# A change to a kernel

A Trainium2 kernel in Tile for eight cores. Each change is traced through the code before it is run; then its result is given, and at the end why.

## The inputs

From the reference program:

~~~python
kernel_name = 'mk_adaln_d1_jaxref_r8_544310'
~~~

The reference program's inputs, by name, type and shape, before any split over the cores:

~~~text
L0_attn_hidden_states: bfloat16 [8, 512, 128]
L0_attn_ln1_g: bfloat16 [128]
L0_attn_ln1_b: bfloat16 [128]
L0_attn_ln2_g: bfloat16 [128]
L0_attn_ln2_b: bfloat16 [128]
L0_attn_q_U: bfloat16 [128, 16, 48]
L0_attn_q_V: bfloat16 [16, 48, 8]
L0_attn_q_b: bfloat16 [16, 8]
L0_attn_k_U: bfloat16 [128, 16, 48]
L0_attn_k_V: bfloat16 [16, 48, 8]
L0_attn_k_b: bfloat16 [16, 8]
L0_attn_v_U: bfloat16 [128, 16, 48]
L0_attn_v_V: bfloat16 [16, 48, 8]
L0_attn_v_b: bfloat16 [16, 8]
L0_attn_out_U: bfloat16 [128, 96]
L0_attn_out_V: bfloat16 [96, 128]
L0_attn_out_b: bfloat16 [128]
L0_attn_fc1_U: bfloat16 [128, 64]
L0_attn_fc1_V: bfloat16 [64, 512]
L0_attn_fc1_b: bfloat16 [512]
L0_attn_fc2_U: bfloat16 [512, 64]
L0_attn_fc2_V: bfloat16 [64, 128]
L0_attn_fc2_b: bfloat16 [128]
L0_ffn_norm_weight: bfloat16 [128]
L0_ffn_router_w: bfloat16 [8, 128]
L0_ffn_sw1: bfloat16 [128, 512]
L0_ffn_sb1: bfloat16 [512]
L0_ffn_sw2: bfloat16 [512, 128]
L0_ffn_sb2: bfloat16 [128]
L0_ffn_ew1: bfloat16 [8, 128, 512]
L0_ffn_eb1: bfloat16 [8, 512]
L0_ffn_ew2: bfloat16 [8, 512, 128]
L0_ffn_eb2: bfloat16 [8, 128]
L0_c: bfloat16 [8, 128]
L0_wmod: bfloat16 [128, 768]
~~~

## The kernel

This version passes the check below.

~~~python
import contextlib
from concourse import mybir, bass
F = mybir.dt.float32
B = mybir.dt.bfloat16
R = mybir.dt.float32r
I32 = mybir.dt.int32
A = mybir.ActivationFunctionType
OP = mybir.AluOpType
AX = mybir.AxisListType
CORES = ("core_a", "core_b", "hbm")
NEG = -1.0e30
P = 128
NT = 4
def input_shard_spec():
    return {
        "L0_attn_hidden_states": (CORES, None, None),
        "L0_c": (CORES, None),
    }
def kernel(tc, ins, outs):
    nc = tc.nc
    g = lambda n: ins["L0_" + n]
    with (
        tc.sbuf_pool(name="per", bufs=1) as per,
        tc.sbuf_pool(name="wk", bufs=2) as wk,
        contextlib.ExitStack() as stack,
    ):
        ps0 = tc.psum_pool(name="ps0", bufs=2)
        ps = ps0.__enter__()
        dma = [nc.sync, nc.scalar, nc.gpsimd]
        def T(shape, dt, name):
            return per.tile(shape, dt, name=name)
        ccol = T([P, 1], B, "ccol")
        nc.scalar.dma_start(out=ccol[:], in_=g("c").rearrange("a p -> p a"))
        wmod = T([P, 768], B, "wmod")
        nc.scalar.dma_start(out=wmod[:], in_=g("wmod")[:, :])
        nc.scalar.preload_act_table_set("natural_log_exp_and_others")
        x_bf = T([P, NT, P], B, "x_bf")
        nc.sync.dma_start(out=x_bf[:], in_=g("attn_hidden_states")[0].rearrange("(n p) d -> p n d", p=P))
        U = {}
        V = {}
        for w in "kqv":
            U[w] = T([P, 768], B, "U" + w)
            V[w] = T([P, 6, 8], B, "V" + w)
        ldU = lambda w, e: e.dma_start(out=U[w][:], in_=g("attn_%s_U" % w).rearrange("d h r -> d (h r)"))
        ldV = lambda w, e: e.dma_start(out=V[w][:], in_=g("attn_%s_V" % w).rearrange("h r e -> (h r) e").rearrange("(p j) e -> p j e", j=6))
        ldU("k", nc.sync)
        ldV("k", nc.sync)
        ldU("q", nc.sync)
        ldV("q", nc.sync)
        prmA = T([4, P], B, "prmA")
        for r0, nm in ((0, "attn_k_b"), (1, "attn_q_b")):
            nc.sync.dma_start(out=prmA[r0:r0 + 1, :], in_=g(nm)[:, :].rearrange("h e -> (h e)").rearrange("(a p) -> a p", p=P))
        nc.sync.dma_start(out=prmA[2:3, :], in_=g("attn_ln1_g").rearrange("(a p) -> a p", p=P))
        nc.sync.dma_start(out=prmA[3:4, :], in_=g("attn_ln1_b").rearrange("(a p) -> a p", p=P))
        ldU("v", nc.sync)
        ldV("v", nc.sync)
        outU = T([P, 96], B, "outU")
        nc.sync.dma_start(out=outU[:], in_=g("attn_out_U")[:, :])
        outV = T([96, P], B, "outV")
        nc.sync.dma_start(out=outV[:], in_=g("attn_out_V")[:, :])
        prm = T([64, P], B, "prm")
        r = 0
        rows = {}
        for nm, n in (("attn_v_b", 1), ("attn_ln2_g", 1), ("attn_ln2_b", 1), ("attn_fc1_b", 4), ("ffn_norm_weight", 1),
                      ("ffn_sb1", 4), ("ffn_eb1", 32), ("ffn_router_w", 8)):
            ap = g(nm)
            src = ap[:, :] if len(ap.shape) == 2 else ap
            if len(ap.shape) == 1:
                src = ap.rearrange("(a p) -> a p", p=P)
            elif nm == "ffn_eb1":
                src = ap.rearrange("e (c p) -> (e c) p", p=P)
            elif nm == "attn_v_b":
                src = ap[:, :].rearrange("h e -> (h e)").rearrange("(a p) -> a p", p=P)
            nc.sync.dma_start(out=prm[r:r + n, :], in_=src)
            rows[nm] = r
            r += n
        nrows = r
        brow = T([1, 2, P], B, "brow")
        nc.sync.dma_start(out=brow[:, 0, :], in_=g("attn_out_b").rearrange("(a p) -> a p", a=1))
        nc.sync.dma_start(out=brow[:, 1, :], in_=g("attn_fc2_b").rearrange("(a p) -> a p", a=1))
        f1U = T([P, 64], B, "f1U")
        nc.sync.dma_start(out=f1U[:], in_=g("attn_fc1_U")[:, :])
        f1V = T([64, 512], B, "f1V")
        nc.sync.dma_start(out=f1V[:], in_=g("attn_fc1_V")[:, :])
        f2U = T([P, 4, 64], B, "f2U")
        nc.sync.dma_start(out=f2U[:], in_=g("attn_fc2_U").rearrange("(c p) r -> p c r", p=P))
        f2V = T([64, P], B, "f2V")
        nc.sync.dma_start(out=f2V[:], in_=g("attn_fc2_V")[:, :])
        eb2 = T([9, P], B, "eb2")
        nc.sync.dma_start(out=eb2[0:8, :], in_=g("ffn_eb2")[:, :])
        nc.sync.dma_start(out=eb2[8:9, :], in_=g("ffn_sb2").rearrange("(a p) -> a p", a=1))
        w1 = T([P, 9, 512], B, "w1")
        w2 = T([P, 9, 4, P], B, "w2")
        onesb = T([P, P], B, "onesb")
        nc.vector.memset(onesb[:], 1.0)
        zer = T([P, 512], B, "zer")
        nc.vector.memset(zer[:], 0.0)
        ident = T([P, P], B, "ident")
        nc.gpsimd.affine_select(out=ident[:], in_=onesb[:], compare_op=OP.is_equal, fill=0.0, base=0,
                                pattern=[[-1, P]], channel_multiplier=1)
        hm0 = T([P, 16], B, "hm0")
        hmask = T([P, 16], B, "hmask")
        nc.gpsimd.affine_select(out=hm0[:], in_=onesb[:, 0:16], compare_op=OP.is_ge, fill=0.0, base=0,
                                pattern=[[-8, 16]], channel_multiplier=1)
        nc.gpsimd.affine_select(out=hmask[:], in_=hm0[:], compare_op=OP.is_ge, fill=0.0, base=7,
                                pattern=[[8, 16]], channel_multiplier=-1)
        mA = T([P, P], B, "mA")
        nc.gpsimd.affine_select(out=mA[:], in_=zer[:, 0:P], compare_op=OP.is_ge, fill=NEG, base=0,
                                pattern=[[-1, P]], channel_multiplier=1)
        epsc = T([P, 1], F, "epsc")
        nc.vector.memset(epsc[:], 1e-5)
        kmask = T([P, 4], F, "kmask")
        nc.vector.tensor_reduce(kmask[:], hmask[:].rearrange("p (j hh) -> p hh j", j=4), axis=AX.X, op=OP.add)
        identR = T([P, P], R, "identR")
        nc.vector.tensor_copy(identR[:], ident[:])
        Va = T([P, NT, 16, 9], B, "Va")
        comb = T([P, NT, 9], F, "comb")
        nhalf = T([P, 4], F, "nhalf")
        st = {}
        def act_rsqrt(out, var, n, tag):
            lv = wk.tile([P, n], F, name="lv" + tag)
            nc.scalar.activation(lv[:], var, A.Ln, bias=epsc[:])
            st["exp"] = nc.scalar.activation(out, lv[:], A.Exp, scale=-0.5)
        def pool_rsqrt(out, var, eps, n, tag):
            v = wk.tile([P, n], F, name="prs" + tag)
            nc.gpsimd.tensor_scalar(v[:], var, eps, None, op0=OP.add)
            return nc.gpsimd.tensor_tensor(out, v[:], nhalf[:, 0:n], op=OP.pow)
        ca = wk.tile([P, 1], F, name="ca")
        nc.vector.scalar_tensor_tensor(ca[:], ccol[:], -1.0, ccol[:], op0=OP.mult, op1=OP.max)
        ce = wk.tile([P, 1], F, name="ce")
        nc.scalar.activation(ce[:], ca[:], A.Exp, scale=-1.0)
        cn = wk.tile([P, 1], F, name="cn")
        nc.vector.scalar_tensor_tensor(cn[:], ccol[:], 0.0, ce[:], op0=OP.is_ge, op1=OP.max)
        cd = wk.tile([P, 1], F, name="cd")
        nc.vector.tensor_scalar(cd[:], ce[:], 1.0, None, op0=OP.add)
        nc.vector.tensor_mul(cn[:], cn[:], ccol[:])
        nc.vector.reciprocal(cd[:], cd[:])
        nc.vector.tensor_mul(cn[:], cn[:], cd[:])
        csil = T([P, P], B, "csil")
        nc.vector.tensor_scalar(csil[:], onesb[:], cn[:], None, op0=OP.mult)
        mod = T([P, 6, P], F, "mod")
        warm_ps = ps.tile([P, 512], F, name="dmy", bufs=1)
        def warm(n):
            for _ in range(n):
                nc.tensor.matmul(warm_ps[:], lhsT=onesb[:], rhs=zer[:], start=True, stop=True)
        pe_pro = tc.manual_schedule(engines={mybir.EngineType.PE})
        pe_pro.__enter__()
        warm(5)
        ups = {}
        def fold_t(w):
            ups[w] = ps.tile([P, 768], B, name="ex")
            for j in range(6):
                nc.tensor.transpose(ups[w][:, j * P:(j + 1) * P], U[w][:].rearrange("d (p j) -> d j p", j=6)[:, j, :], ident[:])
        fold_t("k")
        mps = ps.tile([P, 512], F, name="acc")
        nc.tensor.matmul(mps[:, 0:256], lhsT=csil[:], rhs=wmod[:, 0:256], start=True, stop=True)
        fold_t("q")
        warm(3)
        scA = T([P, P], F, "scA")
        nc.vector.tensor_scalar(scA[:], mps[:, P:2 * P], 1.0, None, op0=OP.add)
        nc.scalar.copy(mod[:, 0, :], mps[:, 0:P])
        def stats(src_of, n, tag):
            st = wk.tile([P, n, 6], F, name="st" + tag)
            mv = wk.tile([P, n, 2], F, name="mv" + tag)
            for i in range(n):
                nc.vector.bn_stats(st[:, i, :], src_of(i))
            for i in range(n):
                nc.vector.bn_aggr(mv[:, i, :], st[:, i, :])
            return mv
        bc = lambda t, n=NT: t.unsqueeze(1).to_broadcast([P, n, P])
        mv = stats(lambda i: x_bf[:, i, :], NT, "x")
        rs = wk.tile([P, NT], F, name="rsx")
        act_rsqrt(rs[:], mv[:, :, 1], NT, "x")
        h = T([P, NT, P], F, "h")
        xn = T([P, NT, P], F, "xn")
        n1 = T([P, NT, P], R, "n1")
        for i in range(NT):
            nc.vector.scalar_tensor_tensor(xn[:, i, :], x_bf[:, i, :], mv[:, i, 0:1], scA[:], op0=OP.subtract, op1=OP.mult)
        for i in range(NT):
            nc.vector.scalar_tensor_tensor(h[:, i, :], xn[:, i, :], rs[:, i:i + 1], mod[:, 0, :], op0=OP.mult, op1=OP.add)
        mv = stats(lambda i: h[:, i, :], NT, "h")
        rs = wk.tile([P, NT], F, name="rsh")
        act_rsqrt(rs[:], mv[:, :, 1], NT, "h")
        nmr = wk.tile([P, NT], F, name="nmrh")
        nc.vector.scalar_tensor_tensor(nmr[:], mv[:, :, 0], -1.0, rs[:], op0=OP.mult, op1=OP.mult)
        for i in range(NT):
            if i % 2:
                nc.scalar.activation(n1[:, i, :], h[:, i, :], A.Identity, bias=nmr[:, i:i + 1], scale=rs[:, i:i + 1])
            else:
                nc.vector.tensor_scalar(n1[:, i, :], h[:, i, :], mv[:, i, 0:1], rs[:, i:i + 1], op0=OP.subtract, op1=OP.mult)
        ISQ = 1.0 / (8.0 ** 0.5)
        Wfv = T([P, P], R, "Wfv")
        vbd = {}
        Wf = {}
        for w in "kqv":
            vbd[w] = T([P, 6, 16, 8], B, "vbd" + w)
            nc.gpsimd.tensor_tensor(vbd[w][:], V[w][:].unsqueeze(2).to_broadcast([P, 6, 16, 8]),
                                    hmask[:].unsqueeze(1).unsqueeze(3).to_broadcast([P, 6, 16, 8]), op=OP.mult)
        nc.gpsimd.memset(Va[:, :, :, 8:9], 1.0)
        nc.gpsimd.memset(comb[:], 1.0)
        nc.gpsimd.memset(nhalf[:], -0.5)
        def fold(w):
            vb = vbd[w]
            ut = T([P, 768], B, "ut" + w)
            nc.scalar.copy(ut[:], ups[w][:])
            wps = ps.tile([P, 512], F, name="mx")
            for j in range(6):
                nc.tensor.matmul(wps[:, 0:P], lhsT=ut[:, j * P:(j + 1) * P], rhs=vb[:, j, :, :].rearrange("p h e -> p (h e)"),
                                 start=(j == 0), stop=(j == 5))
            Wf[w] = Wfv if w == "v" else T([P, P], R, "Wf" + w)
            nc.scalar.activation(Wf[w][:], wps[:, 0:P], A.Copy, scale=ISQ if w == "q" else 1.0)
        fold("k")
        fold("q")
        cpa = ps.tile([P, 512], B, name="pv", bufs=1)
        nc.tensor.transpose(cpa[:, 0:4], prmA[:], ident[0:4, 0:4])
        colA = T([P, 4], F, "colA")
        nc.vector.tensor_copy(colA[:], cpa[:, 0:4])
        qbs = T([P, 1], F, "qbs")
        nc.vector.tensor_scalar(qbs[:], colA[:, 1:2], ISQ, None, op0=OP.mult)
        kbm = T([P, 4], F, "kbm")
        nc.vector.tensor_scalar(kbm[:], kmask[:], colA[:, 0:1], None, op0=OP.mult)
        warm(6)
        fold_t("v")
        x1T = T([P, 512], R, "x1T")
        xps = [ps.tile([P, 512], F, name="acc") for _ in range(2)]
        for i in (2, 3, 0, 1):
            nc.tensor.matmul(xps[i // 2][:, (i % 2) * P:(i % 2 + 1) * P], lhsT=n1[:, i, :], rhs=identR[:], start=True, stop=True)
        nc.vector.tensor_scalar(x1T[:, 256:512], xps[1][:, 0:256], colA[:, 2:3], colA[:, 3:4], op0=OP.mult, op1=OP.add)
        nc.scalar.activation(x1T[:, 0:256], xps[0][:, 0:256], A.Identity, bias=colA[:, 3:4], scale=colA[:, 2:3])
        warm(2)
        fold("v")
        warm(1)
        pe_pro.__exit__(None, None, None)
        ps0.__exit__(None, None, None)
        psA = stack.enter_context(tc.psum_pool(name="psA", bufs=1, reuse_waits="tile"))
        psB_cm = tc.psum_pool(name="psB", bufs=1, reuse_waits="tile")
        psB = psB_cm.__enter__()
        def ext(dt=F, w=512):
            return psA.tile([P, w], dt, name="oth", bufs=1)
        def sct():
            return psB.tile([P, 2, 512], F, name="sc", bufs=3)
        QT = T([P, 512], R, "QT")
        KT = T([P, 4, 512], R, "KT")
        kps = sct()
        nc.tensor.matmul(kps[:, 0, :], lhsT=Wf["k"][:], rhs=x1T[:], start=True, stop=True)
        qps = sct()
        nc.tensor.matmul(qps[:, 0, :], lhsT=Wf["q"][:], rhs=x1T[:], start=True, stop=True)
        nc.scalar.activation(KT[:, 0, :], kps[:, 0, :], A.Identity, bias=kbm[:, 0:1], scale=kmask[:, 0:1])
        nc.vector.tensor_scalar(QT[:, 256:512], qps[:, 0, 256:512], qbs[:], None, op0=OP.add)
        KF = T([P, 512], F, "KF")
        nc.vector.tensor_scalar(KF[:], kps[:, 0, :], colA[:, 0:1], None, op0=OP.add)
        for hh in range(1, 4):
            nc.gpsimd.tensor_scalar(KT[:, hh, :], KF[:], kmask[:, hh:hh + 1], None, op0=OP.mult)
        nc.gpsimd.dma_start(out=w1[:, 8, :], in_=g("ffn_sw1")[:, :])
        nc.gpsimd.dma_start(out=w2[:, 8, :, :], in_=g("ffn_sw2").rearrange("(c p) o -> p c o", p=P))
        for e2 in range(4):
            nc.gpsimd.dma_start(out=w1[:, 2 * e2:2 * e2 + 2, :], in_=g("ffn_ew1")[2 * e2:2 * e2 + 2].rearrange("e d h -> d e h"))
            nc.gpsimd.dma_start(out=w2[:, 2 * e2:2 * e2 + 2, :, :], in_=g("ffn_ew2")[2 * e2:2 * e2 + 2].rearrange("e (c p) o -> p e c o", p=P))
        nc.vector.tensor_scalar(QT[:, 0:256], qps[:, 0, 0:256], qbs[:], None, op0=OP.add)
        def make_v():
            vps = ext()
            for i in range(NT):
                nc.tensor.matmul(vps[:, i * P:(i + 1) * P], lhsT=x1T[:, i * P:(i + 1) * P], rhs=Wfv[:], start=True, stop=True)
            nc.vector.tensor_copy(Va[:, :, :, 0:8], vps[:].rearrange("p (n h e) -> p n h e", n=NT, h=16))
        col = T([P, 64], F, "col")
        rw = T([P, 8], B, "rw")
        C = lambda nm, k=0: col[:, rows[nm] + k:rows[nm] + k + 1]
        def columns():
            cps = ext(B, 1024)
            nc.tensor.transpose(cps[:, 0:nrows], prm[0:nrows, :], ident[0:nrows, 0:nrows])
            nc.vector.tensor_copy(col[:, 0:nrows], cps[:, 0:nrows])
            nc.gpsimd.tensor_copy(rw[:], col[:, rows["ffn_router_w"]:rows["ffn_router_w"] + 8])
            vbb = st["vbb"] = T([P, P], B, "vbb")
            nc.gpsimd.tensor_scalar(vbb[:], onesb[:], C("attn_v_b"), 1.0, op0=OP.mult, op1=OP.mult)
        ouT = T([96, P], B, "ouT")
        fT = T([64, 5, P], B, "fT")
        Wo = T([P, P], B, "Wo")
        F1 = T([P, 512], B, "F1")
        F2 = T([P, 4, P], B, "F2")
        brows = T([P, 2, P], F, "brows")
        hb = T([P, NT, P], F, "hb")
        def ffold1():
            tps = ext(B, 1024)
            nc.tensor.transpose(tps[0:96, 0:P], outU[:], ident[:])
            nc.tensor.transpose(tps[0:64, P:2 * P], f1U[:], ident[:])
            for cki in range(4):
                nc.tensor.transpose(tps[0:64, (2 + cki) * P:(3 + cki) * P], f2U[:, cki, :], ident[:])
            nc.vector.tensor_copy(ouT[:], tps[0:96, 0:P])
            nc.vector.tensor_copy(fT[:], tps[0:64, P:6 * P].rearrange("p (a b) -> p a b", b=P))
        def ffold2():
            wps = ext()
            nc.tensor.matmul(wps[:, 0:P], lhsT=ouT[:], rhs=outV[:], start=True, stop=True)
            nc.vector.tensor_copy(Wo[:], wps[:, 0:P])
        def ffold3():
            wps = ext()
            nc.tensor.matmul(wps[:], lhsT=fT[:, 0, :], rhs=f1V[:], start=True, stop=True)
            nc.vector.tensor_copy(F1[:], wps[:])
        def ffold4():
            wps = ext()
            for cki in range(4):
                nc.tensor.matmul(wps[:, cki * P:(cki + 1) * P], lhsT=fT[:, 1 + cki, :], rhs=f2V[:], start=True, stop=True)
            nc.vector.tensor_mul(F2[:], wps[:].rearrange("p (a b) -> p a b", b=P), bc(gate["a"][:]))
        scB = T([P, P], F, "scB")
        xg = T([P, NT, P], F, "xg")
        def scale_w2():
            for e in (8, 0, 1, 2, 3, 4, 5, 6, 7):
                nc.gpsimd.tensor_mul(w2[:, e, :, :], w2[:, e, :, :], bc(gate["b"][:]))
                if e == 8:
                    nc.gpsimd.tensor_mul(eb2[:], eb2[:], gate["b"][0:9, :])
        gate = {}
        def mod_rest():
            mp2 = ext()
            nc.tensor.matmul(mp2[:], lhsT=csil[:], rhs=wmod[:, 256:768], start=True, stop=True)
            nc.vector.tensor_copy(mod[:, 2:6, :], mp2[:].rearrange("p (a b) -> p a b", b=P))
            for nm, i in (("a", 2), ("b", 5)):
                s = T([P, P], F, "gs" + nm)
                nc.gpsimd.tensor_scalar(s[:], mod[:, i, :], 0.0, 2.0, op0=OP.is_ge, op1=OP.mult)
                nc.gpsimd.tensor_scalar(s[:], s[:], -1.0, 1.0, op0=OP.add, op1=OP.mult)
                gt = T([P, P], F, "gate" + nm)
                nc.gpsimd.tensor_mul(gt[:], s[:], mod[:, i, :])
                nc.gpsimd.tensor_scalar(gt[:], gt[:], 0.25, 1.0, op0=OP.max, op1=OP.mult)
                nc.gpsimd.tensor_mul(gt[:], gt[:], s[:])
                gate[nm] = gt
            nc.gpsimd.tensor_scalar(scB[:], mod[:, 4, :], 1.0, 1.0, op0=OP.add, op1=OP.mult)
        def ffold5():
            bps = ext()
            nc.tensor.matmul(bps[:, 0:P], lhsT=st["vbb"][:], rhs=Wo[:], start=True, stop=False, skip_group_check=True)
            nc.tensor.matmul(bps[:, 0:P], lhsT=onesb[0:1, :], rhs=brow[:, 0, :], start=False, stop=True, skip_group_check=True)
            nc.tensor.matmul(bps[:, P:2 * P], lhsT=onesb[0:1, :], rhs=brow[:, 1, :], start=True, stop=True, skip_group_check=True)
            nc.vector.tensor_copy(brows[:], bps[:, 0:2 * P].rearrange("p (a b) -> p a b", b=P))
            nc.gpsimd.tensor_add(hb[:], h[:], bc(brows[:, 0, :]))
            t = T([P, P], F, "gfb")
            nc.gpsimd.tensor_mul(t[:], gate["a"][:], brows[:, 1, :])
            nc.gpsimd.tensor_add(xg[:], x_bf[:], bc(t[:]))
        rj = lambda j: slice(32 * j, 32 * j + 32)
        units = [(3, jp, (hh,)) for hh in range(4) for jp in range(2)]
        units += [(2, jp, (hh,)) for hh in range(4) for jp in range(2)]
        units += [(1, jp, (2 * x, 2 * x + 1)) for x in range(2) for jp in range(2)]
        units += [(0, jp, (0, 1, 2, 3)) for jp in range(2)]
        pTs = {}
        pvt = {}
        def pvtile():
            st["pv"] = psA.tile([P, 512], F, name="pv", bufs=1)
            return st["pv"][:, 0:288].rearrange("p (a h e) -> p a h e", a=2, e=9)
        def warm2(n):
            if 0 in pvt:
                for _ in range(n):
                    nc.tensor.matmul(st["pv"][:, 288:512], lhsT=onesb[:], rhs=zer[:, 0:224], start=True, stop=True, skip_group_check=True)
        def front(u):
            s, jp, hhs = units[u]
            W = (s + 1) * P
            n = len(hhs)
            sc = sct()
            for k, hh in enumerate(hhs):
                for b in range(2):
                    j = 2 * jp + b
                    nc.tensor.matmul(sc[:, b, k * W:(k + 1) * W], lhsT=QT[rj(j), s * P:(s + 1) * P], rhs=KT[rj(j), hh, 0:W],
                                     start=(k == 0), stop=False, skip_group_check=True)
            for k in range(n):
                for b in range(2):
                    nc.tensor.matmul(sc[:, b, (k + 1) * W - P:(k + 1) * W], lhsT=ident[:], rhs=mA[:], start=False, stop=True, skip_group_check=True)
            small = n > 2
            nm = wk.tile([P, 2, n], B if small else F, name="nm%d" % n, bufs=4)
            nc.vector.tensor_reduce(nm[:], sc[:, :, 0:n * W].rearrange("p b (k w) -> p b k w", w=W), axis=AX.X, op=OP.max, negate=True)
            def finish():
                ex = wk.tile([P, 2, n, W], B, name="ex%d" % (n * W), bufs=4)
                if small:
                    for b in range(2):
                        nc.tensor.matmul(sc[:, b, :].rearrange("p (k w) -> p k w", w=W), lhsT=ident[:],
                                         rhs=nm[:, b, :].unsqueeze(2).to_broadcast([P, n, W]), start=False, stop=True, skip_group_check=True)
                    st["exp"] = nc.scalar.activation(ex[:].rearrange("p b n w -> p b (n w)"), sc[:], A.Exp)
                else:
                    for b in range(2):
                        for k in range(n):
                            st["exp"] = nc.scalar.activation(ex[:, b, k, :], sc[:, b, k * W:(k + 1) * W], A.Exp, bias=nm[:, b, k:k + 1])
                pT = wk.tile([P, 2, n, s + 1, P], B, name="pT%d" % (n * W), bufs=6)
                nc.sync.dma_start_transpose(out=pT[:].rearrange("p b n k q -> p (b n k) q"), in_=ex[:].rearrange("p b n w -> p (b n w)"))
                pTs[u] = pT
            return finish
        def back(u):
            s, jp, hhs = units[u]
            G = 0 if s >= 2 else 1
            if G not in pvt:
                pvt[G] = pvtile()
            pT = pTs.pop(u)
            for b in range(2):
                for k, hh in enumerate(hhs):
                    hd = 4 * (2 * jp + b) + hh
                    for kt in range(s + 1):
                        nc.tensor.matmul(pvt[G][:, s % 2, hd, :], lhsT=pT[:, b, k, kt, :], rhs=Va[:, kt, hd, :],
                                         start=(kt == 0), stop=(kt == s), skip_group_check=True)
        def normalise(G):
            ctx = T([P, 2, 16, 8], B, "ctx%d" % G)
            rd = wk.tile([P, 2, 16], F, name="rd")
            nc.vector.reciprocal(rd[:], pvt[G][:, :, :, 8])
            nc.vector.tensor_mul(ctx[:], pvt[G][:, :, :, 0:8], rd[:].unsqueeze(3).to_broadcast([P, 2, 16, 8]))
            return ctx
        G1, G2 = (2, 2), (0, 2)
        fillers = [None, make_v, None, mod_rest, None, columns, None, ffold1, None, ffold2, None, ffold3, None, ffold4, None, ffold5, scale_w2]
        LAG = 6
        with tc.manual_schedule(engines={mybir.EngineType.PE}):
            pend = {}
            for u in range(len(units) + 2):
                late = pend.pop(u - 2, None)
                if late:
                    late()
                if u < len(units):
                    pend[u] = front(u)
                if u - 1 in pend and len(units[u - 1][2]) < 4:
                    pend.pop(u - 1)()
                if u >= LAG and u - LAG < 16:
                    back(u - LAG)
                f = fillers.pop(0) if fillers else None
                if f:
                    f()
        xm = T([P, NT, P], F, "xm")
        x2T = T([P, 512], B, "x2T")
        nT = T([P, 512], B, "nT")
        cbT = T([9, 512], B, "cbT")
        nosync = mybir.DependencyInfo(mybir.DependencyClass.NoSync, mybir.DependencyReason.DATA)
        def mid(G, ctx, oth):
            t0, n = G
            N = n * P
            sl = slice(t0 * P, t0 * P + N)
            tg = slice(t0, t0 + n)
            v2 = lambda t: t.rearrange("p (a b) -> p a b", b=P)
            cp = oth(B, 1024)
            for o in range(n):
                nc.tensor.transpose(cp[:, o * P:(o + 1) * P], ctx[:, o, :, :].rearrange("p h e -> p (h e)"), ident[:])
            cT = wk.tile([P, N], B, name="cT")
            nc.vector.tensor_copy(cT[:], cp[:, 0:N])
            ap = oth()
            for o in range(n):
                nc.tensor.matmul(ap[:, o * P:(o + 1) * P], lhsT=cT[:, o * P:(o + 1) * P], rhs=Wo[:], start=True, stop=True)
            h2 = wk.tile([P, n, P], F, name="h2")
            nc.vector.tensor_add(h2[:], v2(ap[:, 0:N]), hb[:, tg, :])
            mv2 = stats(lambda o: h2[:, o, :], n, "m")
            rs2 = wk.tile([P, n], F, name="rs2")
            if t0 == 2:
                act_rsqrt(rs2[:], mv2[:, :, 1], n, "m")
                po = None
            else:
                po = pool_rsqrt(rs2[:], mv2[:, :, 1], 1e-5, n, "a")
            n2 = wk.tile([P, n, P], B, name="n2")
            for o in range(n):
                nc.vector.tensor_scalar(n2[:, o, :], h2[:, o, :], mv2[:, o, 0:1], rs2[:, o:o + 1], op0=OP.subtract, op1=OP.mult)
            xh = wk.tile([P, n, P], F, name="xh")
            xi = nc.gpsimd.tensor_mul(xh[:], h2[:], bc(gate["a"][:], n))
            if po:
                tc.add_manual_dep(xi.ins, po.ins.name, nosync, reason="the root first")
            nc.gpsimd.tensor_add(xh[:], xh[:], xg[:, tg, :])
            yield
            tp = oth(B, 1024)
            for o in range(n):
                nc.tensor.transpose(tp[:, o * P:(o + 1) * P], n2[:, o, :], ident[:])
            nc.vector.tensor_scalar(x2T[:, sl], tp[:, 0:N], C("attn_ln2_g"), C("attn_ln2_b"), op0=OP.mult, op1=OP.add)
            yield
            gl = wk.tile([P, 4, N], B, name="gl")
            for c2 in range(2):
                hp = psC.tile([P, 512], F, name="ha", bufs=2)
                for c in (2 * c2, 2 * c2 + 1):
                    o = (c % 2) * N
                    nc.tensor.matmul(hp[:, o:o + N], lhsT=F1[:, c * P:(c + 1) * P], rhs=x2T[:, sl], start=True, stop=True)
                for c in (2 * c2, 2 * c2 + 1):
                    o = (c % 2) * N
                    gi = nc.scalar.activation(gl[:, c, :], hp[:, o:o + N], A.Gelu_apprx_tanh, bias=C("attn_fc1_b", c))
                    tc.add_manual_dep(gi.ins, st["exp"].ins.name, nosync, reason="one table load")
            yield
            mp = oth()
            for o in range(n):
                for c in range(4):
                    nc.tensor.matmul(mp[:, o * P:(o + 1) * P], lhsT=gl[:, c, o * P:(o + 1) * P], rhs=F2[:, c, :], start=(c == 0), stop=(c == 3))
            nc.vector.tensor_add(xm[:, tg, :], v2(mp[:, 0:N]), xh[:])
            mv3 = stats(lambda o: xm[:, t0 + o, :], n, "m")
            rs3 = wk.tile([P, n], F, name="rs3")
            pool_rsqrt(rs3[:], mv3[:, :, 1], 1e-5, n, "b")
            h3 = wk.tile([P, n, P], F, name="h3")
            for o in range(n):
                nc.vector.scalar_tensor_tensor(h3[:, o, :], xm[:, t0 + o, :], mv3[:, o, 0:1], scB[:], op0=OP.subtract, op1=OP.mult)
            for o in range(n):
                nc.vector.scalar_tensor_tensor(h3[:, o, :], h3[:, o, :], rs3[:, o:o + 1], mod[:, 3, :], op0=OP.mult, op1=OP.add)
            sq = wk.tile([P, P], F, name="sq")
            ms = wk.tile([P, n], F, name="ms")
            for o in range(n):
                nc.vector.tensor_tensor_reduce(sq[:], h3[:, o, :], h3[:, o, :], 1.0 / 128.0, 1e-8, OP.mult, OP.add, ms[:, o:o + 1])
            rr = wk.tile([P, n], F, name="rr")
            nc.gpsimd.tensor_tensor(rr[:], ms[:], nhalf[:, 0:n], op=OP.pow)
            nn = wk.tile([P, n, P], B, name="nn")
            for o in range(n):
                nc.vector.tensor_scalar(nn[:, o, :], h3[:, o, :], rr[:, o:o + 1], None, op0=OP.mult)
            yield
            tp = oth(B, 1024)
            for o in range(n):
                nc.tensor.transpose(tp[:, o * P:(o + 1) * P], nn[:, o, :], ident[:])
            nc.vector.tensor_scalar(nT[:, sl], tp[:, 0:N], C("ffn_norm_weight"), None, op0=OP.mult)
            yield
            lp = oth()
            for o in range(n):
                nc.tensor.matmul(lp[:, o * 8:o * 8 + 8], lhsT=nT[:, (t0 + o) * P:(t0 + o + 1) * P], rhs=rw[:], start=True, stop=True)
            pr = wk.tile([P, n, 8], F, name="pr")
            nc.scalar.activation(pr[:], lp[:, 0:n * 8].rearrange("p (a b) -> p a b", b=8), A.Tanh, scale=0.5)
            nc.vector.tensor_scalar(pr[:], pr[:], 0.5, 0.5, op0=OP.mult, op1=OP.add)
            m8 = wk.tile([P, n, 8], F, name="m8")
            pm = wk.tile([P, n, 8], F, name="pm")
            for o in range(n):
                nc.vector.max(m8[:, o, :], pr[:, o, :])
                nc.vector.scalar_tensor_tensor(pm[:, o, :], pr[:, o, :], m8[:, o, 1:2], pr[:, o, :], op0=OP.is_ge, op1=OP.mult)
            dn = wk.tile([P, n], F, name="dn")
            nc.vector.tensor_reduce(dn[:], pm[:], axis=AX.X, op=OP.add)
            nc.vector.tensor_scalar(dn[:], dn[:], 1e-6, None, op0=OP.add)
            nc.vector.reciprocal(dn[:], dn[:])
            nc.vector.tensor_mul(comb[:, tg, 0:8], pm[:], dn[:].unsqueeze(2).to_broadcast([P, n, 8]))
            cbb = wk.tile([P, n, 9], B, name="cbb")
            nc.gpsimd.tensor_copy(cbb[:], comb[:, tg, :])
            yield
            tp = oth(B, 1024)
            for o in range(n):
                nc.tensor.transpose(tp[0:9, o * P:(o + 1) * P], cbb[:, o, :], ident[:])
            nc.vector.tensor_copy(cbT[:, sl], tp[0:9, 0:N])
            yield
        acc = T([P, NT, P], F, "moeacc")
        mine = T([P, NT, P], B, "mine")
        seen = set()
        def hidden(e, t0, n):
            N = n * P
            hs = wk.tile([P, 4, 512], B, name="hs", bufs=3)
            bias = lambda c: C("ffn_sb1", c) if e == 8 else C("ffn_eb1", e * 4 + c)
            per_bank = 512 // N
            for c0 in range(0, 4, per_bank):
                if n == 4:
                    act = c0 != 1
                else:
                    act = c0 == 0 or e % 2 == 0
                hp = psC.tile([P, 512], F, name="ha" if act else "hd", bufs=2)
                for c in range(c0, c0 + per_bank):
                    o = (c - c0) * N
                    nc.tensor.matmul(hp[:, o:o + N], lhsT=w1[:, e, c * P:(c + 1) * P], rhs=nT[:, t0 * P:t0 * P + N], start=True, stop=True)
                for c in range(c0, c0 + per_bank):
                    o = (c - c0) * N
                    if act:
                        nc.scalar.activation(hs[:, c, 0:N], hp[:, o:o + N], A.Relu, bias=bias(c))
                    else:
                        nc.vector.tensor_scalar(hs[:, c, 0:N], hp[:, o:o + N], bias(c), 0.0, op0=OP.add, op1=OP.max)
            return hs
        def output(e, t0, n, hs, last=False):
            op_ = psC.tile([P, 512], F, name="acc", bufs=2)
            for o in range(n):
                for c in range(4):
                    nc.tensor.matmul(op_[:, o * P:(o + 1) * P], lhsT=hs[:, c, o * P:(o + 1) * P], rhs=w2[:, e, c, :],
                                     start=(c == 0 and (e != 8 or o == 0)), stop=(c == 3 and e != 8), skip_group_check=(e == 8))
            def combine():
                if e == 8:
                    for o in range(n):
                        nc.tensor.matmul(op_[:, o * P:(o + 1) * P], lhsT=cbT[:, (t0 + o) * P:(t0 + o + 1) * P], rhs=eb2[:], start=False, stop=True, skip_group_check=True)
                prev = acc if t0 in seen else xm
                if e == 8:
                    nc.vector.tensor_add(acc[:, t0:t0 + n, :], op_[:, 0:n * P].rearrange("p (a b) -> p a b", b=P), prev[:, t0:t0 + n, :])
                else:
                    for o in range(n):
                        t = t0 + o
                        fin = last or (last is None and t >= 2)
                        nc.vector.scalar_tensor_tensor((mine if fin else acc)[:, t, :], op_[:, o * P:(o + 1) * P], comb[:, t, e:e + 1],
                                                       (acc if t in seen else xm)[:, t, :], op0=OP.mult, op1=OP.add)
                for o in range(n):
                    seen.add(t0 + o)
            return combine
        with tc.manual_schedule(engines={mybir.EngineType.PE}):
            ctx1 = normalise(0)
            m1 = mid(G1, ctx1, ext)
            next(m1)
            next(m1)
            for u in range(16, len(units)):
                back(u)
            ctx2 = normalise(1)
            psB_cm.__exit__(None, None, None)
            psC = stack.enter_context(tc.psum_pool(name="psC", bufs=2, reuse_waits="tile"))
            next(m1)
            m2 = mid(G2, ctx2, lambda dt=F, w=512: psA.tile([P, w], dt, name="pv", bufs=1))
            next(m2)
            next(m1)
            next(m2)
            next(m2)
            next(m1)
            hs8 = hidden(8, 2, 2)
            next(m1)
            next(m2)
            hs0 = hidden(0, 2, 2)
            cb8 = output(8, 2, 2, hs8)
            hs1 = hidden(1, 2, 2)
            next(m1)
            cb8()
            output(0, 2, 2, hs0)()
            hs2 = hidden(2, 2, 2)
            output(1, 2, 2, hs1)()
            next(m2)
            output(2, 2, 2, hs2)()
            next(m2)
            pend = hidden(3, 0, 4)
            for e in range(3, 8):
                nxt = hidden(e + 1, 0, 4) if e < 7 else hidden(8, 0, 2)
                if e == 4:
                    next(m2)
                output(e, 0, 4, pend, last=None if e == 7 else False)()
                pend = nxt
            for e, e2 in ((8, 0), (0, 1), (1, 2), (2, None)):
                nxt = hidden(e2, 0, 2) if e2 is not None else None
                output(e, 0, 2, pend, last=(e == 2))()
                pend = nxt
        for G in (G1, G2):
            every = T([P, 8, 2 * P], B, "every%d" % G[0])
            with tc.collective(replica_groups=[list(range(8))], shared_outs=[every[:]], sems=1) as cc:
                (recv,) = cc.sems
                cc.remote_dma_broadcast_einops(every[:], mine[:, G[0]:G[0] + 2, :].rearrange("p n d -> p (n d)"), remote_sem=recv, repeat="R p f -> S p R f")
                cc.wait_inc(recv, 16, acquire=[every[:]])
            for o in range(2):
                s0 = (G[0] + o) * P
                (nc.sync, nc.scalar)[o].dma_start(out=outs[0][:, s0:s0 + P, :].rearrange("r p d -> p r d"), in_=every[:, :, o * P:(o + 1) * P])
~~~

## The check

Each version is built for the chip and then run in the instruction-level simulator with its race detector on. The run must end, and the outputs must be finite and agree with the reference within bounds. A version can fail by a data race, a semaphore race, a deadlock, NaN or inf, wrong values, a read of memory that it has not written, or a refusal by the build. The simulator fills memory that was never written with NaN and refuses most reads of bytes that still belong to an earlier tile. Tile gives a tile its slot at its first write; tiles of one tag take their slots in the order in which the code first writes them, while other ready work may be reordered; a deadlock over slots is found when the kernel is built.

## Change 1, to the kernel above

~~~diff
--- before.py
+++ after.py
@@ -397,22 +397,6 @@
             return ctx
         G1, G2 = (2, 2), (0, 2)
         fillers = [None, make_v, None, mod_rest, None, columns, None, ffold1, None, ffold2, None, ffold3, None, ffold4, None, ffold5, scale_w2]
-        LAG = 6
-        with tc.manual_schedule(engines={mybir.EngineType.PE}):
-            pend = {}
-            for u in range(len(units) + 2):
-                late = pend.pop(u - 2, None)
-                if late:
-                    late()
-                if u < len(units):
-                    pend[u] = front(u)
-                if u - 1 in pend and len(units[u - 1][2]) < 4:
-                    pend.pop(u - 1)()
-                if u >= LAG and u - LAG < 16:
-                    back(u - LAG)
-                f = fillers.pop(0) if fillers else None
-                if f:
-                    f()
         xm = T([P, NT, P], F, "xm")
         x2T = T([P, 512], B, "x2T")
         nT = T([P, 512], B, "nT")
@@ -429,6 +413,7 @@
                 nc.tensor.transpose(cp[:, o * P:(o + 1) * P], ctx[:, o, :, :].rearrange("p h e -> p (h e)"), ident[:])
             cT = wk.tile([P, N], B, name="cT")
             nc.vector.tensor_copy(cT[:], cp[:, 0:N])
+            yield
             ap = oth()
             for o in range(n):
                 nc.tensor.matmul(ap[:, o * P:(o + 1) * P], lhsT=cT[:, o * P:(o + 1) * P], rhs=Wo[:], start=True, stop=True)
@@ -526,12 +511,12 @@
             hs = wk.tile([P, 4, 512], B, name="hs", bufs=3)
             bias = lambda c: C("ffn_sb1", c) if e == 8 else C("ffn_eb1", e * 4 + c)
             per_bank = 512 // N
-            for c0 in range(0, 4, per_bank):
+            def step(c0):
                 if n == 4:
                     act = c0 != 1
                 else:
                     act = c0 == 0 or e % 2 == 0
-                hp = psC.tile([P, 512], F, name="ha" if act else "hd", bufs=2)
+                hp = psC.tile([P, 512], F, name="ha" if act else "hd", bufs=2 if act else 1)
                 for c in range(c0, c0 + per_bank):
                     o = (c - c0) * N
                     nc.tensor.matmul(hp[:, o:o + N], lhsT=w1[:, e, c * P:(c + 1) * P], rhs=nT[:, t0 * P:t0 * P + N], start=True, stop=True)
@@ -541,71 +526,92 @@
                         nc.scalar.activation(hs[:, c, 0:N], hp[:, o:o + N], A.Relu, bias=bias(c))
                     else:
                         nc.vector.tensor_scalar(hs[:, c, 0:N], hp[:, o:o + N], bias(c), 0.0, op0=OP.add, op1=OP.max)
-            return hs
-        def output(e, t0, n, hs, last=False):
-            op_ = psC.tile([P, 512], F, name="acc", bufs=2)
-            for o in range(n):
+            return hs, [lambda c0=c0: step(c0) for c0 in range(0, 4, per_bank)]
+        def output(e, t0, n, hs, last=()):
+            box = []
+            def step(o):
+                if not box:
+                    box.append(psC.tile([P, 512], F, name="acc", bufs=3))
+                op_ = box[0][:, o * P:(o + 1) * P]
+                t = t0 + o
                 for c in range(4):
-                    nc.tensor.matmul(op_[:, o * P:(o + 1) * P], lhsT=hs[:, c, o * P:(o + 1) * P], rhs=w2[:, e, c, :],
-                                     start=(c == 0 and (e != 8 or o == 0)), stop=(c == 3 and e != 8), skip_group_check=(e == 8))
-            def combine():
+                    nc.tensor.matmul(op_, lhsT=hs[:, c, o * P:(o + 1) * P], rhs=w2[:, e, c, :], start=(c == 0), stop=(c == 3 and e != 8))
                 if e == 8:
-                    for o in range(n):
-                        nc.tensor.matmul(op_[:, o * P:(o + 1) * P], lhsT=cbT[:, (t0 + o) * P:(t0 + o + 1) * P], rhs=eb2[:], start=False, stop=True, skip_group_check=True)
-                prev = acc if t0 in seen else xm
+                    nc.tensor.matmul(op_, lhsT=cbT[:, t * P:(t + 1) * P], rhs=eb2[:], start=False, stop=True)
+                prev = (acc if t in seen else xm)[:, t, :]
+                dst = (mine if t in last else acc)[:, t, :]
+                seen.add(t)
                 if e == 8:
-                    nc.vector.tensor_add(acc[:, t0:t0 + n, :], op_[:, 0:n * P].rearrange("p (a b) -> p a b", b=P), prev[:, t0:t0 + n, :])
+                    nc.vector.tensor_add(dst, op_, prev)
                 else:
-                    for o in range(n):
-                        t = t0 + o
-                        fin = last or (last is None and t >= 2)
-                        nc.vector.scalar_tensor_tensor((mine if fin else acc)[:, t, :], op_[:, o * P:(o + 1) * P], comb[:, t, e:e + 1],
-                                                       (acc if t in seen else xm)[:, t, :], op0=OP.mult, op1=OP.add)
-                for o in range(n):
-                    seen.add(t0 + o)
-            return combine
+                    nc.vector.scalar_tensor_tensor(dst, op_, comb[:, t, e:e + 1], prev, op0=OP.mult, op1=OP.add)
+            return [lambda o=o: step(o) for o in range(n)]
+        def weave(a, b):
+            steps = [((i + 0.5) / len(a), 0, f) for i, f in enumerate(a)] + [((i + 0.5) / len(b), 1, f) for i, f in enumerate(b)]
+            for _, _, f in sorted(steps, key=lambda x: x[:2]):
+                f()
+        def warm3(n):
+            if n:
+                w = psC.tile([P, 512], F, name="hd", bufs=1)
+                for _ in range(n):
+                    nc.tensor.matmul(w[:], lhsT=onesb[:], rhs=zer[:], start=True, stop=True)
         with tc.manual_schedule(engines={mybir.EngineType.PE}):
-            ctx1 = normalise(0)
-            m1 = mid(G1, ctx1, ext)
-            next(m1)
+            pend = {}
+            backs = list(range(16))
+            hook = {}
+            for u in range(len(units) + 2):
+                late = pend.pop(u - 2, None)
+                if late:
+                    late()
+                if u < len(units):
+                    pend[u] = front(u)
+                if u - 1 in pend and len(units[u - 1][2]) < 4:
+                    pend.pop(u - 1)()
+                want = u - 5 if u < 17 else {17: 14, 18: 16}.get(u, 16)
+                while backs and backs[0] < want:
+                    back(backs.pop(0))
+                if u == 18:
+                    ctx1 = normalise(0)
+                    m1 = mid(G1, ctx1, ext)
+                if u in (19, 20, 21):
+                    next(m1)
+                f = fillers.pop(0) if fillers else None
+                if f:
+                    f()
+            psB_cm.__exit__(None, None, None)
+            psC = stack.enter_context(tc.psum_pool(name="psC", bufs=2, reuse_waits="tile"))
             next(m1)
             for u in range(16, len(units)):
                 back(u)
             ctx2 = normalise(1)
-            psB_cm.__exit__(None, None, None)
-            psC = stack.enter_context(tc.psum_pool(name="psC", bufs=2, reuse_waits="tile"))
-            next(m1)
             m2 = mid(G2, ctx2, lambda dt=F, w=512: psA.tile([P, w], dt, name="pv", bufs=1))
             next(m2)
             next(m1)
             next(m2)
+            warm3(4)
             next(m2)
+            next(m2)
+            warm3(5)
             next(m1)
-            hs8 = hidden(8, 2, 2)
+            h0, s0 = hidden(0, 2, 2)
+            weave(s0, [])
             next(m1)
             next(m2)
-            hs0 = hidden(0, 2, 2)
-            cb8 = output(8, 2, 2, hs8)
-            hs1 = hidden(1, 2, 2)
-            next(m1)
-            cb8()
-            output(0, 2, 2, hs0)()
-            hs2 = hidden(2, 2, 2)
-            output(1, 2, 2, hs1)()
-            next(m2)
-            output(2, 2, 2, hs2)()
-            next(m2)
-            pend = hidden(3, 0, 4)
-            for e in range(3, 8):
-                nxt = hidden(e + 1, 0, 4) if e < 7 else hidden(8, 0, 2)
-                if e == 4:
+            jobs = [(1, 2, 2), (2, 2, 2), (8, 2, 2)] + [(e, 0, 4) for e in range(3, 8)] + [(8, 0, 2), (0, 0, 2), (1, 0, 2), (2, 0, 2)]
+            cur = (0, 2, 2), h0
+            for i, j in enumerate(jobs + [None]):
+                if j == (8, 2, 2):
+                    next(m1)
+                if j == (3, 0, 4):
                     next(m2)
-                output(e, 0, 4, pend, last=None if e == 7 else False)()
-                pend = nxt
-            for e, e2 in ((8, 0), (0, 1), (1, 2), (2, None)):
-                nxt = hidden(e2, 0, 2) if e2 is not None else None
-                output(e, 0, 2, pend, last=(e == 2))()
-                pend = nxt
+                    next(m2)
+                if j == (6, 0, 4):
+                    next(m2)
+                hn, sn = hidden(*j) if j else (None, [])
+                (e, t0, n), hc = cur
+                last = (2, 3) if e == 7 else (0, 1) if j is None else ()
+                weave(sn, output(e, t0, n, hc, last))
+                cur = j, hn
         for G in (G1, G2):
             every = T([P, 8, 2 * P], B, "every%d" % G[0])
             with tc.collective(replica_groups=[list(range(8))], shared_outs=[every[:]], sems=1) as cc:
~~~

### Trace

1. The hunks in order.
- The attention loop is removed after `fillers`, together with `LAG`.
- `mid` gains a `yield` after `cT`, so it now has 8 yields.
- `hidden` returns `hs` plus a list of closures, and tag `hd` goes to `bufs=1`.
- `output` returns one closure per token, tag `acc` goes to `bufs=3`, and the e=8 matmuls change start/stop and lose `skip_group_check`.
- `weave` and `warm3` are new; `warm3` uses tag `hd`.
- The attention loop returns inside the one `with tc.manual_schedule` PE block, with a new schedule for `back`, `normalise(0)` and `next(m1)`.
- `psB` closes and `psC` opens earlier, and a `jobs` list drives the experts.

2. PSUM space. `psA` holds `oth` and `pv`, one bank each. `psB` holds `sc`, [P,2,512] fp32, 2 banks times 3 = 6. `psC` holds `ha` 2, `hd` 1, `acc` 3 = 6. That is 8 of 8 banks before and after the switch. Each tag gets the same count at every call: `bufs=2 if act else 1` in `hidden`, 2 for `ha` in `mid`, 1 for `hd` in `warm3`. It fits. SBUF gains no tile.

3. Attention loop. There are 8+8+4+2 = 22 units, so u runs 0..23. For u=6, `want`=1 gives back(0). At u=16, `want`=11 gives back(10). At u=17, 14 gives backs 11 to 13. At u=18, 16 gives backs 14 and 15. Is `pTs[15]` set by then? finish(15) runs at u=16 through `pend.pop(u - 1)()`, so yes; finish(13) ran at u=14. Units 20 and 21 have four heads and finish as `late` at u=22 and 23. `pend` is then empty before `psB_cm.__exit__`.

4. pT slots. Tag `pT512` serves units 0–7 and 16–21, and `pT384` serves 8–15, with 6 slots each. Unit 14 is the seventh of `pT384`; its finish is at u=15, and back(8) is at u=14. Unit 15 needs back(9), at u=15, and finishes at u=16. Units 16–21 take six slots of `pT512` before any of their backs. Their previous owners are among units 0–7, whose backs all end by u=13. No PE instruction waits on a later PE instruction here. For `sc`, front(21) reuses the slot of unit 18, whose exp is emitted at u=19. That closes.

5. Tag `pv`, one slot. `pvt[0]` is written by backs 0–15 and read by `normalise(0)` at u=18. `pvt[1]` is first written by back(16), after the loop. Does anything keep `pvt[0]` alive? `warm2` is never called, so the reads in `normalise(0)` are the last. `m2` takes `pv` for `cp` only after `normalise(1)` has read `pvt[1]`, and each of its `oth` tiles is drained before the next.

6. `m1` in the loop. It advances at u=19, 20 and 21. Fillers number 17 and end with `scale_w2` at u=16, so `oth` is free of later fillers. `Wo` (u=9), `hb` and `xg` (u=15), `gate` (u=3) and `col` (u=5) precede their readers. Stage 3 writes `x2T`; only stage 4 names `psC`, and that is the `next(m1)` after `psC` is entered.

7. Gelu's manual dependency. `st["exp"]` is set by `act_rsqrt` at u=20, then overwritten by finish(20) at u=22 and finish(21) at u=23. Gelu of `m1` therefore orders behind unit 21's exp. That exp depends only on PE work emitted earlier, so no cycle arises. The first `ha` write waits for an `sc` tile whose readers are also earlier.

8. Counting generator steps. `m1`: 3 in the loop, then 1 (gl), 1 (mp..nn), 1 (nT), 1 (comb, cbb), 1 at `j == (8, 2, 2)` (cbT) = 8. `m2`: Y1, Y2, Y3, Y4, Y5 before the jobs, two at (3,0,4), one at (6,0,4) = 8. No `StopIteration`.

9. Reads against those writes. hidden(0,2,2) comes after `m1`'s nT. output(0,2,2), at i=0, needs `comb[:, 2:4]`, written by the seventh step just before. output(8,2,2) runs at i=3; `cbT` for tokens 2,3 was written at i=2. hidden(3,0,4) follows `m2`'s nT, and output(3,0,4) reads comb[0:2], written by step 7 at i=3. output(8,0,2), at i=9, reads `cbT` written at i=6. `xm[0:2]` is written by `m2` step 5. Every producer is emitted first.

10. Sums. Tokens 2,3 take experts 0,1,2,8,3..7; at e=7 `last=(2, 3)` sends the result to `mine`. Tokens 0,1 take 3..7,8,0,1,2; when `j is None`, `cur` is (2,0,2) and `last=(0, 1)`. The `prev` test precedes `seen.add(t)`, so the first contribution reads `xm` once. Nine contributions each, and all four `mine` rows are written.

11. Accumulation bits. Within one `acc` bank, token o runs c=0 with start, c=1..3, then for e=8 the `eb2` matmul with `start=False, stop=True`. Does start of o=1 spoil o=0? The Trainium skill's PSUM page says first_mm clears bits, not data, over the bank; o=0 is already complete, so its sum stays. Interleaved `hidden` matmuls use other banks. The old e=8 form with one start is no longer needed, since groups no longer overlap.

12. Bank collision. After step o=0, VectorE reads columns 0..127 while PE may want columns 128..255 of the same bank. Both go through one tile, and Tile orders two engines in one bank of one tensor. PE waits for that combine, whose other inputs (`comb`, `prev`) are emitted earlier, so it ends. The K=9 `eb2` matmul follows K=128 matmuls into the same columns; the Trainium skill's TensorE page has MATMULs start and complete in program order, and both tiles begin at row 0, so they are not disjoint row tiles.

13. Tag `hd`, one slot. The order is warm3(4), warm3(5), hidden(1,2,2) at c0=2, then c0=1 of experts 3..7. Warm tiles are only written, by full start/stop matmuls, and release at their last matmul; later ones wait for VectorE's read into `hs`. `hs` has 3 slots and two live tiles. `weave` with an empty list divides nothing, and its keys differ in the first two fields, so closures are never compared. Lambdas bind `c0=c0` and `o=o`.

14. wk tags under the new order. `stm`/`mvm`: m1Y2, m1Y5, m2Y2, m2Y5 with 2 slots. The third reuses m1Y2's, last read by `n2`; the fourth reuses m1Y5's, last read by `h3`. Both are done without needing later PE work. `cT`, `h2`, `xh`, `gl`, `h3`, `nn` are allocated twice each, within 2 slots. Rebinding `e`, `t0`, `n`, `s0` in the kernel's scope touches no closure, since each helper has its own parameters.

15. Weighing. No fault was found. The riskiest new access is the per-token VectorE read of an `acc` bank that PE goes on to write; it closes because `box[0]` is one tile and each group ends before its `scalar_tensor_tensor` or `tensor_add`. The residual risk is a slot cycle in the single-buffered tags, which the emission order above does not show. The forecast is a pass.

Verdict before the run: it passes the check (chance of passing: 88 in 100).

### Result

The version passed the check.

## Why change 1 passed

A near version read memory that it had not written, or went out of bounds:

~~~text
concourse.bass_interp.WorkerFailure: Worker process crashed during simulation: 1 (exit code 1), 2 (exit code 1), 3 (exit code 1), 4 (exit code 1), 5 (exit code 1), 6 (exit code 1), 7 (exit code 1), 8 (exit code 1)
Worker 1 raised RuntimeError: Attempt to read data for psum tensor pv_503 (id: 24) accessed memory that's potentially conflicting with
- ex_314 (line 151, id: 8)
(The other workers' errors are in this exception's `raised`, and on stderr.)
~~~

From that version to this one:

~~~diff
--- before.py
+++ after.py
@@ -568,5 +568,5 @@
                 if u - 1 in pend and len(units[u - 1][2]) < 4:
                     pend.pop(u - 1)()
-                want = u - 5 if u < 17 else {17: 13, 18: 15}.get(u, 16)
+                want = u - 5 if u < 17 else {17: 14, 18: 16}.get(u, 16)
                 while backs and backs[0] < want:
                     back(backs.pop(0))
~~~

The closest place to break is `ctx1 = normalise(0)` at u=18, whose `reciprocal` and `tensor_mul` read all 16 heads of both halves of `pvt[0]`. Those columns are written only by `back(0)` to `back(15)`. Unit 15 is `(2, 1, (3,))` and supplies heads 11 and 15 of half 0.

The line that keeps this right is `{17: 14, 18: 16}.get(u, 16)`. At u=17 the loop `while backs and backs[0] < want` emits backs 11, 12 and 13. At u=18 it emits 14 and 15, above `normalise(0)` in the same trip.

With `{17: 13, 18: 15}`, u=17 stops at back 12 and u=18 at back 14. `back(15)` then comes at u=19, after the read. The columns of heads 11 and 15 were not yet written through the `pv` tile, so the bytes still counted as an older tile's. The message says so: a read of `pv_503` meets `ex_314`, a tile of the earlier pool `ps0`. It does not name the reading instruction, but the one changed line only moves `back` calls, and the only reads of a `pv` tile that this puts ahead of a write are those in `normalise(0)`.

The deciding rule comes from the message and the check's text: most reads of bytes still held by an earlier tile are refused, and this one was. Tile makes a read like this one wait only for writers that the code has already issued.

On a chip. No chip run of this version is shown, and a pass in the simulator leaves that open.

The trace in hindsight. The forecast was right. Steps 3 and 5 decided it: step 3 puts backs 14 and 15 at u=18, and step 5 has `normalise(0)` read what "backs 0–15" wrote. Neither says outright that the `while` loop stands above `normalise(0)`.

Step 13 is false in "then c0=1 of experts 3..7" as the end of the `hd` order: `hidden(1, 0, 2)` takes `hd` once more, at c0=2, because e=1 is odd. That use also closes, as the previous `hd` tile's VectorE read is issued earlier.

Step 15 picked the `acc` bank as riskiest; the near version's run shows that the count before `normalise(0)` was the tight one. The pass settles the doubt about a slot cycle. No step rested on left-out lines.

To carry over. When a change reschedules a loop that fills an accumulator tile piece by piece, count by hand which pieces have been issued at the trip where the reader of the whole tile is issued. An off-by-one leaves columns that still belong to an earlier tile.
